# Row-maximum transfers moved from the ACT queue to the sync queue, with the stacking of later groups unrolled and interleaved between them

A Trainium2 kernel in raw Bass, reviewed for correctness before it was run.

## The reference

~~~python
import numpy as np
import jax
import jax.numpy as jnp
def _softmax(x, axis=-1):
    return jax.nn.softmax(x, axis=axis)
def _gelu(x):
    return jax.nn.gelu(x, approximate=True)
def _silu(x):
    return jax.nn.silu(x)
def _sigmoid(x):
    return jax.nn.sigmoid(x)
def _layernorm(x, axis=-1, eps=1e-05):
    m = jnp.mean(x, axis=axis, keepdims=True)
    v = jnp.var(x, axis=axis, keepdims=True)
    return (x - m) / jnp.sqrt(v + eps)
def _scatter_add(tgt, idx, src, axis=0):
    return tgt.at[idx].add(src)
def _segment_sum(src, seg, n):
    return jax.ops.segment_sum(src, seg, n)
kernel_name = 'mk_cond_seq_d2_seqx_r8_2f1e09'
def setup_inputs(seed: int=0):
    np.random.seed(seed)
    _w = jnp.asarray
    def _rec_inputs():
        import jax
        import jax.numpy as jnp
        _rk = jax.random.key(seed)
        x = -0.0002928 + 1 * jax.random.normal(jax.random.fold_in(_rk, 1), (16, 128, 128), jnp.float32)
        _lenS = 128 - jax.random.randint(jax.random.fold_in(_rk, 7), (16,), 0, max(1, 128 // 4) + 1, jnp.int32)
        _lenS2 = 128 - jax.random.randint(jax.random.fold_in(_rk, 8), (16,), 0, max(1, 128 // 4) + 1, jnp.int32)
        cond_1024 = 0.000887014 + 1.03683 * jax.random.normal(jax.random.fold_in(_rk, 11), (16, 128), jnp.float32)
        _validS = jnp.arange(128)[None, :] < _lenS[:, None]
        _validS2 = jnp.arange(128)[None, :] < _lenS2[:, None]
        _causal = jnp.tril(jnp.ones((128, 128), dtype=bool))
        mask_BxS_bf0 = jnp.logical_not(jnp.ones((16, 128), dtype=bool))
        mask_BxSxSx11_ik0 = jnp.where(jnp.ones((16, 128, 128, 11), dtype=bool), 0, 1).astype(jnp.int32)
        return (x, cond_1024, mask_BxS_bf0, mask_BxSxSx11_ik0)
    x, cond_1024, mask_BxS_bf0, mask_BxSxSx11_ik0 = _rec_inputs()
    def _L0_cond_setup():
        import math
        import jax, jax.numpy as jnp
        import numpy as np
        H = 128
        NH = 16
        HD = H // NH
        CD = 128
        MLP = 512
        EPS = 1e-05
        def _layernorm(x):
            mu = jnp.mean(x, axis=-1, keepdims=True)
            var = jnp.var(x, axis=-1, keepdims=True)
            return (x - mu) * jax.lax.rsqrt(var + EPS)
        def _adaln(x, cond, W, b):
            ss = cond @ W.T + b
            scale, shift = jnp.split(ss, 2, axis=-1)
            return _layernorm(x) * (1.0 + scale[:, None, :]) + shift[:, None, :]
        key = jax.random.key(seed)
        ks = jax.random.split(key, 16)
        s = 0.02
        inp = {'x': jax.random.normal(ks[0], (2, 256, H), jnp.float32), 'cond': jax.random.normal(ks[1], (2, CD), jnp.float32), 'key_padding_mask': jnp.zeros((2, 256), dtype=bool), 'w_adaln1': jax.random.normal(ks[2], (2 * H, CD), jnp.float32) * s, 'b_adaln1': jnp.zeros((2 * H,), jnp.float32), 'w_adaln2': jax.random.normal(ks[3], (2 * H, CD), jnp.float32) * s, 'b_adaln2': jnp.zeros((2 * H,), jnp.float32), 'wq': jax.random.normal(ks[4], (H, H), jnp.float32) * s, 'bq': jnp.zeros((H,), jnp.float32), 'wk': jax.random.normal(ks[5], (H, H), jnp.float32) * s, 'bk': jnp.zeros((H,), jnp.float32), 'wv': jax.random.normal(ks[6], (H, H), jnp.float32) * s, 'bv': jnp.zeros((H,), jnp.float32), 'wo': jax.random.normal(ks[7], (H, H), jnp.float32) * s, 'bo': jnp.zeros((H,), jnp.float32), 'w1': jax.random.normal(ks[8], (MLP, H), jnp.float32) * s, 'b1': jnp.zeros((MLP,), jnp.float32), 'w2': jax.random.normal(ks[9], (H, MLP), jnp.float32) * s, 'b2': jnp.zeros((H,), jnp.float32)}
        return inp
    _L0_cond_all = _L0_cond_setup()
    _L0_cond_in = {k: v for k, v in _L0_cond_all.items() if k in ('w_adaln1', 'b_adaln1', 'w_adaln2', 'b_adaln2', 'wq', 'bq', 'wk', 'bk', 'wv', 'bv', 'wo', 'bo', 'w1', 'b1', 'w2', 'b2')}
    del _L0_cond_all
    def _L1_cond_setup():
        import jax, jax.numpy as jnp
        import numpy as np
        NONGT = 20
        H = 16
        NEG = -9000000000000000.0
        def _gat_attention(self_feat, cond_adj, label_bias, Wq, bq, Wk, bk, Wout, bout):
            B, N, F = self_feat.shape
            ng = min(NONGT, N)
            dh = F // H
            kv = self_feat[:, :ng]
            qh = (self_feat @ Wq.T + bq).reshape(B, N, H, dh)
            kh = (kv @ Wk.T + bk).reshape(B, ng, H, dh)
            aff = jnp.einsum('bnhd,bmhd->bnhm', qh, kh) * (1.0 / np.sqrt(dh))
            mask = cond_adj[:, :, None, :] > 0
            aff = jnp.where(mask, aff, NEG) + label_bias[:, :, None, :]
            w = jax.nn.softmax(aff, axis=-1)
            out_t = jnp.einsum('bnhm,bmf->bnhf', w, kv)
            out = jnp.einsum('bnhf,hgf->bnhg', out_t, Wout) + bout.reshape(H, F // H)
            return out.reshape(B, N, F)
        def _forward(v, q, adj, W_self, b_self, w_bias, b_bias, Wq, bq, Wk, bk, Wout, bout):
            adj_f = adj.astype(jnp.float32)
            exp_v = v
            row_zero = exp_v.sum(-1) == 0
            q_exp = jnp.where(row_zero[..., None], 0.0, q[:, None, :])
            vcq = jnp.concatenate([exp_v, q_exp], axis=-1)
            self_feat = vcq @ W_self.T + b_self
            output = self_feat
            for d in range(2):
                A = adj_f if d == 0 else jnp.swapaxes(adj_f, 1, 2)
                A = A[:, :, :NONGT, :]
                cond = A.sum(-1)
                vb = A @ w_bias + b_bias
                output = output + _gat_attention(self_feat, cond, vb, Wq[d], bq[d], Wk[d], bk[d], Wout[d], bout[d])
            rel = jax.nn.relu(output)
            return exp_v + rel
        key = jax.random.key(seed)
        ks = jax.random.split(key, 8)
        B, N, L, F, Q = (32, 36, 11, 128, 128)
        IN = F + Q
        s = 0.02
        return {'v': jax.random.normal(ks[0], (B, N, F), jnp.float32), 'q': jax.random.normal(ks[1], (B, Q), jnp.float32), 'adj': jax.random.randint(ks[2], (B, N, N, L), 0, 2, jnp.int32), 'W_self': jax.random.normal(ks[3], (F, IN), jnp.float32) * s, 'b_self': jnp.zeros((F,), jnp.float32), 'w_bias': jax.random.normal(ks[4], (L,), jnp.float32) * s, 'b_bias': jnp.zeros((), jnp.float32), 'Wq': jax.random.normal(ks[5], (2, F, F), jnp.float32) * s, 'bq': jnp.zeros((2, F), jnp.float32), 'Wk': jax.random.normal(ks[6], (2, F, F), jnp.float32) * s, 'bk': jnp.zeros((2, F), jnp.float32), 'Wout': jax.random.normal(ks[7], (2, H, F // H, F), jnp.float32) * s, 'bout': jnp.zeros((2, F), jnp.float32)}
    _L1_cond_all = _L1_cond_setup()
    _L1_cond_in = {k: v for k, v in _L1_cond_all.items() if k in ('W_self', 'b_self', 'w_bias', 'b_bias', 'Wq', 'bq', 'Wk', 'bk', 'Wout', 'bout')}
    del _L1_cond_all
    return {'x': x, 'cond_1024': cond_1024, 'mask_BxS_bf0': mask_BxS_bf0, 'mask_BxSxSx11_ik0': mask_BxSxSx11_ik0, 'L0_cond_w_adaln1': _L0_cond_in['w_adaln1'], 'L0_cond_b_adaln1': _L0_cond_in['b_adaln1'], 'L0_cond_w_adaln2': _L0_cond_in['w_adaln2'], 'L0_cond_b_adaln2': _L0_cond_in['b_adaln2'], 'L0_cond_wq': _L0_cond_in['wq'], 'L0_cond_bq': _L0_cond_in['bq'], 'L0_cond_wk': _L0_cond_in['wk'], 'L0_cond_bk': _L0_cond_in['bk'], 'L0_cond_wv': _L0_cond_in['wv'], 'L0_cond_bv': _L0_cond_in['bv'], 'L0_cond_wo': _L0_cond_in['wo'], 'L0_cond_bo': _L0_cond_in['bo'], 'L0_cond_w1': _L0_cond_in['w1'], 'L0_cond_b1': _L0_cond_in['b1'], 'L0_cond_w2': _L0_cond_in['w2'], 'L0_cond_b2': _L0_cond_in['b2'], 'L1_cond_W_self': _L1_cond_in['W_self'], 'L1_cond_b_self': _L1_cond_in['b_self'], 'L1_cond_w_bias': _L1_cond_in['w_bias'], 'L1_cond_b_bias': _L1_cond_in['b_bias'], 'L1_cond_Wq': _L1_cond_in['Wq'], 'L1_cond_bq': _L1_cond_in['bq'], 'L1_cond_Wk': _L1_cond_in['Wk'], 'L1_cond_bk': _L1_cond_in['bk'], 'L1_cond_Wout': _L1_cond_in['Wout'], 'L1_cond_bout': _L1_cond_in['bout']}
def reference(x, cond_1024, mask_BxS_bf0, mask_BxSxSx11_ik0, L0_cond_w_adaln1, L0_cond_b_adaln1, L0_cond_w_adaln2, L0_cond_b_adaln2, L0_cond_wq, L0_cond_bq, L0_cond_wk, L0_cond_bk, L0_cond_wv, L0_cond_bv, L0_cond_wo, L0_cond_bo, L0_cond_w1, L0_cond_b1, L0_cond_w2, L0_cond_b2, L1_cond_W_self, L1_cond_b_self, L1_cond_w_bias, L1_cond_b_bias, L1_cond_Wq, L1_cond_bq, L1_cond_Wk, L1_cond_bk, L1_cond_Wout, L1_cond_bout):
    import jax
    import jax.numpy as jnp
    def _L0_cond_ref(x, cond, key_padding_mask, w_adaln1, b_adaln1, w_adaln2, b_adaln2, wq, bq, wk, bk, wv, bv, wo, bo, w1, b1, w2, b2):
        import math
        import jax, jax.numpy as jnp
        import numpy as np
        H = 128
        NH = 16
        HD = H // NH
        CD = 128
        MLP = 512
        EPS = 1e-05
        def _layernorm(x):
            mu = jnp.mean(x, axis=-1, keepdims=True)
            var = jnp.var(x, axis=-1, keepdims=True)
            return (x - mu) * jax.lax.rsqrt(var + EPS)
        def _adaln(x, cond, W, b):
            ss = cond @ W.T + b
            scale, shift = jnp.split(ss, 2, axis=-1)
            return _layernorm(x) * (1.0 + scale[:, None, :]) + shift[:, None, :]
        B, L, D = x.shape
        normed = _adaln(x, cond, w_adaln1, b_adaln1)
        q = (normed @ wq.T + bq).reshape(B, L, NH, HD)
        k = (normed @ wk.T + bk).reshape(B, L, NH, HD)
        v = (normed @ wv.T + bv).reshape(B, L, NH, HD)
        scale = math.sqrt(HD)
        scores = jnp.einsum('blhd,bmhd->bhlm', q, k) / scale
        scores = jnp.where(key_padding_mask[:, None, None, :], -jnp.inf, scores)
        attn = jax.nn.softmax(scores, axis=-1)
        attn_out = jnp.einsum('bhlm,bmhd->blhd', attn, v).reshape(B, L, D)
        x = x + attn_out @ wo.T + bo
        normed = _adaln(x, cond, w_adaln2, b_adaln2)
        h = jax.nn.gelu(normed @ w1.T + b1, approximate=False)
        x = x + h @ w2.T + b2
        return x
    def _L1_cond_ref(v, q, adj, W_self, b_self, w_bias, b_bias, Wq, bq, Wk, bk, Wout, bout):
        import jax, jax.numpy as jnp
        import numpy as np
        NONGT = 20
        H = 16
        NEG = -9000000000000000.0
        def _gat_attention(self_feat, cond_adj, label_bias, Wq, bq, Wk, bk, Wout, bout):
            B, N, F = self_feat.shape
            ng = min(NONGT, N)
            dh = F // H
            kv = self_feat[:, :ng]
            qh = (self_feat @ Wq.T + bq).reshape(B, N, H, dh)
            kh = (kv @ Wk.T + bk).reshape(B, ng, H, dh)
            aff = jnp.einsum('bnhd,bmhd->bnhm', qh, kh) * (1.0 / np.sqrt(dh))
            mask = cond_adj[:, :, None, :] > 0
            aff = jnp.where(mask, aff, NEG) + label_bias[:, :, None, :]
            w = jax.nn.softmax(aff, axis=-1)
            out_t = jnp.einsum('bnhm,bmf->bnhf', w, kv)
            out = jnp.einsum('bnhf,hgf->bnhg', out_t, Wout) + bout.reshape(H, F // H)
            return out.reshape(B, N, F)
        def _forward(v, q, adj, W_self, b_self, w_bias, b_bias, Wq, bq, Wk, bk, Wout, bout):
            adj_f = adj.astype(jnp.float32)
            exp_v = v
            row_zero = exp_v.sum(-1) == 0
            q_exp = jnp.where(row_zero[..., None], 0.0, q[:, None, :])
            vcq = jnp.concatenate([exp_v, q_exp], axis=-1)
            self_feat = vcq @ W_self.T + b_self
            output = self_feat
            for d in range(2):
                A = adj_f if d == 0 else jnp.swapaxes(adj_f, 1, 2)
                A = A[:, :, :NONGT, :]
                cond = A.sum(-1)
                vb = A @ w_bias + b_bias
                output = output + _gat_attention(self_feat, cond, vb, Wq[d], bq[d], Wk[d], bk[d], Wout[d], bout[d])
            rel = jax.nn.relu(output)
            return exp_v + rel
        return _forward(v, q, adj, W_self, b_self, w_bias, b_bias, Wq, bq, Wk, bk, Wout, bout)
    x = _L0_cond_ref(x, cond_1024, mask_BxS_bf0, L0_cond_w_adaln1, L0_cond_b_adaln1, L0_cond_w_adaln2, L0_cond_b_adaln2, L0_cond_wq, L0_cond_bq, L0_cond_wk, L0_cond_bk, L0_cond_wv, L0_cond_bv, L0_cond_wo, L0_cond_bo, L0_cond_w1, L0_cond_b1, L0_cond_w2, L0_cond_b2)
    x = _L1_cond_ref(x, cond_1024, mask_BxSxSx11_ik0, L1_cond_W_self, L1_cond_b_self, L1_cond_w_bias, L1_cond_b_bias, L1_cond_Wq, L1_cond_bq, L1_cond_Wk, L1_cond_bk, L1_cond_Wout, L1_cond_bout)
    return x
_drawn_inputs = setup_inputs
def setup_inputs(seed=0):
    import zlib
    import numpy as np
    out = dict(_drawn_inputs(seed))
    spreads = {'L0_cond_b_adaln1': (0.0, 0.8),
     'L0_cond_b_adaln2': (0.0, 0.8),
     'L0_cond_bq': (0.0, 0.8),
     'L0_cond_bk': (0.0, 0.8),
     'L0_cond_bv': (0.0, 0.395),
     'L0_cond_bo': (0.0, 0.1),
     'L0_cond_b1': (0.0, 0.341),
     'L0_cond_b2': (0.0, 0.1),
     'L1_cond_b_self': (0.0, 0.1),
     'L1_cond_bq': (0.0, 0.1),
     'L1_cond_bk': (0.0, 0.1),
     'L1_cond_bout': (0.0, 0.1)}
    factors = {'L0_cond_w_adaln1': 4.967,
     'L0_cond_w_adaln2': 3.371,
     'L0_cond_wq': 8.0,
     'L0_cond_wk': 8.0,
     'L0_cond_wv': 4.218}
    for name, (base, spread) in spreads.items():
        noise = np.random.default_rng([zlib.crc32(name.encode()), seed]).standard_normal(out[name].shape)
        drawn = base * np.exp(spread * noise) if base else spread * noise
        out[name] = jnp.asarray(drawn.astype(out[name].dtype))
    for name, factor in factors.items():
        out[name] = (out[name] * factor).astype(out[name].dtype)
    return out
~~~

## The kernel before

This version passed the check below.

Parts that the change does not touch are left out, as marked.

~~~python
from contextlib import ExitStack
import numpy as np
import concourse.bass as bass
from concourse import mybir
ALU = mybir.AluOpType
ACT = mybir.ActivationFunctionType
AX = mybir.AxisListType
F32 = mybir.dt.float32
BF16 = mybir.dt.bfloat16
I32 = mybir.dt.int32
U8 = mybir.dt.uint8
P = 128
B = 16
NH = 16
HD = 8
MC = 4
GB = 4
NG = B // GB
GT = GB * P
M = 20
L = 11
HC = 6
CHUNK_HEAD = (0, 6, 10)
CHUNK_NEW = (0, 0, 2)
ROWS = HC * M
QK_SCALE = float(1.0 / np.sqrt(HD))
EPS = 1e-5
NEG = -9000000000000000.0
MASKED = -1e30
NP = NH // 2
Q_PARTS = (0, 0, 1, 1, 0, 2)
K_PARTS = (0, 1, 0, 1, 2, 0)
ROW_MASK = len(Q_PARTS) * 2 * HD
ROW_NEGMAX = ROW_MASK + 1
ROWS_S = ROW_NEGMAX
ROWS_ST = ROW_NEGMAX + 6
N_STACK = 3 * len(Q_PARTS) + 1
W_NAMES = (("wq", P), ("wk", P), ("wv", P), ("wa1", 2 * P), ("cond", B), ("wa2", 2 * P), ("ws", 2 * P),
           ("wo", P), ("w1", MC * P), ("w2", MC * P), ("gq", 2 * P), ("gk", 2 * P), ("gout", 6 * HC * HD))
W_AT = {}
# ... lines 41 to 44 left out
W_COLS = _n
W_FIRST = W_AT["wo"]
V_NAMES = (("bq", 1), ("bk", 1), ("bv", 1), ("bo", 0), ("ba1", 2), ("ba2", 2), ("bself", 1), ("b1", MC),
           ("b2", 1), ("gbq", 2), ("gbk", 2), ("gbout", 2))
V_AT = {}
# ... lines 50 to 53 left out
V_COLS = _n
def build(nc, x, wall, vecs, bo_row, edge_w, mask_cols, mask_row, adj, out):
    with ExitStack() as ctx:
        def sb(name, shape, dt=F32):
            return ctx.enter_context(nc.sbuf_tensor(name, shape, dt))
        def sem(name):
            return ctx.enter_context(nc.semaphore(name))
        psum = ctx.enter_context(nc.psum_tensor("psum", [P, 8, 512], F32))
# ... lines 62 to 66 left out
        mask_r = sb("mask_r", [1, B * P], U8)
        mask_neg = sb("mask_neg", [1, B * P], BF16)
        keep = sb("keep", [P, B])
        ident = sb("ident", [P, P])
# ... lines 71 to 84 left out
        v_aug = v_mem[:].rearrange("p (b h d) -> p b h d", b=B, h=NH)
        parts = sb("parts", [P, 3, 2, B * P], BF16)
        attn_all = sb("attn_all", [P, B, P])
        sfT_all = v_mem[:, 0:B * P]
# ... lines 89 to 92 left out
        rstd = sb("rstd", [P, GB])
        norm_mem = sb("norm_mem", [P, 2 * GT])
        split_mem = sb("split_mem", [P, 4 * GT])
        xn = norm_mem[:, 0:GT].rearrange("p (b d) -> p b d", b=GB)
        nT = norm_mem[:, GT:2 * GT]
        qk32 = split_mem[:, 0:2 * GT].rearrange("p (s t) -> p s t", s=2)
        rest = split_mem[:, 2 * GT:4 * GT].rearrange("p (s t) -> p s t", s=2)
        QSIDE, KSIDE = 2 * NP * GT, 2 * NH * GT
        stack_mem = sb("stack_mem", [P, QSIDE + KSIDE], BF16)
        q_all, k_all = stack_mem[:, 0:QSIDE], stack_mem[:, QSIDE:QSIDE + KSIDE]
        q_stack = q_all.rearrange("r (g p j t) -> r g p j t", g=2, p=NP, j=GB)
        k_stack = k_all.rearrange("r (g p s j t) -> r g p s j t", g=2, p=NP, s=2, j=GB)
        late_mem = stack_mem[:].bitcast(F32)
        row_max = sb("row_max", [P, NH])
# ... lines 107 to 109 left out
        pair_max, pair_rest = (t[:].rearrange("q (p s) -> q p s", s=2) for t in (row_max, neg_rest))
        neg_rows = sb("neg_rows", [3 * NH, 2, P], BF16)
        probs_mem = sb("probs_mem", [P, 4 * 512])
        probsT = probs_mem[:].rearrange("p (c t) -> p c t", c=4)
        v_fixed = sb("v_fixed", [P, GB, NH, HD + 1])
        o_rows = norm_mem[:].rearrange("p (j t) -> p j t", j=2)
        den_inv = sb("den_inv", [P, NH])
        attn_g, x_bo, x1, xn2 = (split_mem[:, n * GT:(n + 1) * GT].rearrange("p (b d) -> p b d", b=GB)
                                 for n in range(4))
        attnT = norm_mem[:, 0:GT]
        n2T = norm_mem[:, GT:2 * GT]
        x1T_all = late_mem[:, 0:B * P]
        feat_all = late_mem[:, B * P:3 * B * P].rearrange("p (a t) -> p a t", a=2)
        hT = probs_mem[:].rearrange("p (c t) -> p c t", c=MC)
        nonzero = sb("nonzero", [B, GT])
        adj_int = sb("adj_int", [P, B * M * L], I32)
        adj_f = sb("adj_f", [P, B * M * L])
# ... lines 127 to 129 left out
        HM = NH * M
# ... lines 131 to 148 left out
        names = """x_first_loaded vec_loaded x_loaded edge_added bout_made feat_ready bq_made w_loaded wrest_loaded small_loaded ones_made ident_made ident_bf_made masks_made
            head_mask_a chunk_mask_a chunk_mask_b batch_mask_a batch_mask_b keep_made mask_neg_made bias_made condT_in ada_ready ada_done qvec_ready bank6_read
            k_zeroed stack_in stack_ones_in v_fixed_in
            ln1_stats ln1_mv ln1_eps ln1_rstd xn_ready xT_ready nT_ready q_ready k_ready v_ready qk_copied v_done
            keep_col split_hi split_r split_mid split_done
            s_ready max_done neg_zeroed neg_hi neg_r neg_mid neg_done neg_turned neg_copied st_ready exp_done pv_done
            o_zeroed o_copied o_turned den_done norm_done
            attn_g_ready attn_turned attnT_ready wo_ready x_bo_ready x1_ready ln2_stats ln2_mv ln2_eps ln2_rstd
            xn2_ready x1_turned xn2_turned x1T_ready n2T_ready h_ready gelu_ready y_ready x2T_ready rowsum_ready
            nonzero_ready sf_ready sfT_done
            adj0_loaded adj1_loaded adj_cast edge_prod edge_bias_done edge_sum_done edge_keep_done edge_neg_done edge_mb_done
            gq_ready gk_ready gqT_done kblk_done aff_ready aff_masked aff_biased aff_maxed aff_centred gw_ready
            gw_turned gwT_done feat_copied key_feat_copied vb_ready vblk_done gpv_ready fT_ready gden_done
            gnorm_done gsum_done gpre_done y_done""".split()
        s = {n: sem(n) for n in names}
        negmax_in = [sem(f"negmax_in{j}") for j in range(GB)]
        out_done = [sem(f"out_done{j}") for j in range(GB)]
        def W(name, n=P, at=0):
            return w[:, W_AT[name] + at:W_AT[name] + at + n]
        def V(name, n=1, at=0):
            return vec[:, V_AT[name] + at:V_AT[name] + at + n]
        def bank(k):
            return psum[:, k, :]
        def group(t, g):
            return t[:, bass.ts(g, GT)]
        def known(b):
            return isinstance(b, int)
        def reuse(eng, semaphore, value, b, first):
            if not known(b) or b >= first:
                eng.wait_ge(semaphore, value)
        block = ctx.enter_context(nc.Block())
        @block.sync
        def _(sp):
            sp.dma_start(x_all[:, 0:GB, :], x[0:GB].rearrange("b t d -> t b d")).then_inc(s["x_first_loaded"], 16)
            sp.dma_start(w[:, 0:W_FIRST], wall[:, 0:W_FIRST]).then_inc(s["w_loaded"], 16)
            sp.dma_start(x_all[:, GB:, :], x[GB:].rearrange("b t d -> t b d")).then_inc(s["x_loaded"], 16)
            sp.dma_start(adj_int[:], adj[0]).then_inc(s["adj0_loaded"], 16)
            sp.dma_start(w[:, W_FIRST:], wall[:, W_FIRST:]).then_inc(s["wrest_loaded"], 16)
            sp.wait_ge(s["ones_made"], 1)
            sp.wait_ge(s["k_zeroed"], 2)
            sp.dma_start(q_all[ROW_MASK:ROW_MASK + 1].rearrange("r (a t) -> r a t", t=B * P),
                         ones_bf[0:1].unsqueeze(1).to_broadcast([1, QSIDE // (B * P), B * P])).then_inc(s["stack_ones_in"], 16)
            for n in range(2):
                row = ROW_NEGMAX + 3 * n
                sp.dma_start(k_stack[row:row + 3, :, :, n].rearrange("r g p j t -> r (g p) (j t)"),
                             ones_bf[0:3, 0:GT].unsqueeze(1).to_broadcast([3, 2 * NP, GT])).then_inc(s["stack_ones_in"], 16)
            sp.wait_ge(s["mask_neg_made"], 1)
            def stack(g, turn):
                sp.wait_ge(s["split_done"], g + 1)
                reuse(sp, s["stack_in"], 16 * N_STACK * g, g, 1)
                reuse(sp, s["st_ready"], 4 * GB * (g - 1), g, 2)
                for n, part in enumerate(Q_PARTS):
                    sp.dma_start(q_stack[2 * n * HD:2 * (n + 1) * HD, turn].rearrange("r p j t -> r p (j t)"),
                                 parts[:, part, 0, bass.ts(g, GT)]).then_inc(s["stack_in"], 16)
                for n, part in enumerate(K_PARTS):
                    for i in range(2):
                        row = (2 * n + i) * HD
                        sp.dma_start(k_stack[row:row + HD, turn, :, i].rearrange("r p j t -> r p (j t)"),
                                     parts[i * P // 2:(i + 1) * P // 2, part, 1, bass.ts(g, GT)]).then_inc(s["stack_in"], 16)
                sp.dma_start(k_stack[ROW_MASK:ROW_MASK + 1, turn].rearrange("r p s j t -> r (p s) (j t)"),
                             group(mask_neg, g).unsqueeze(1).to_broadcast([1, NH, GT])).then_inc(s["stack_in"], 16)
            stack(0, 0)
            stack(1, 1)
            with sp.Fori(1, NG // 2) as pair:
                stack(2 * pair, 0)
                stack(2 * pair + 1, 1)
            with sp.Fori(0, NG) as g:
                for j in range(GB):
                    b = GB * g + j
                    sp.wait_ge(s["y_done"], b + 1)
                    sp.dma_start(out[bass.ds(b, 1)].rearrange("b t d -> t b d"), y_all[:, bass.ds(b, 1), :]).then_inc(out_done[j], 16)
            for j in range(GB):
                sp.wait_ge(out_done[j], 16 * NG)
        @block.gpsimd
        def _(pool):
            nc.gpsimd.memset(minus_half[:], -0.5).then_inc(s["masks_made"], 1)
            nc.gpsimd.memset(ident[:], 0.0).then_inc(s["ident_made"], 1)
            pool.wait_ge(s["ident_made"], 1)
            nc.gpsimd.affine_select(out=ident[:], in_=ident[:], compare_op=ALU.not_equal, fill=1.0, base=0,
                                    pattern=[[-1, P]], channel_multiplier=1).then_inc(s["ident_made"], 1)
            pool.wait_ge(s["ident_made"], 2)
            nc.gpsimd.tensor_copy(ident_bf[:], ident[:]).then_inc(s["ident_bf_made"], 1)
            nc.gpsimd.memset(ones_bf, 1.0).then_inc(s["ones_made"], 1)
            nc.gpsimd.memset(neg_all[:], 0.0).then_inc(s["neg_zeroed"], 1)
            pool.wait_ge(s["masks_made"], 1)
            def rstd_of(eps_sem, rstd_sem, g):
                pool.wait_ge(eps_sem, g + 1)
                nc.gpsimd.tensor_tensor(rstd[:], var_eps[:], minus_half[:], ALU.pow).then_inc(rstd_sem, 1)
            def split_low(g):
                mid, lo = (parts[:, n, :, bass.ts(g, GT)] for n in (1, 2))
                pool.wait_ge(s["split_mid"], g + 1)
                nc.gpsimd.tensor_tensor(lo, rest, mid, ALU.subtract).then_inc(s["split_done"], 1)
            rstd_of(s["ln1_eps"], s["ln1_rstd"], 0)
            nc.gpsimd.memset(k_all[:, KSIDE // 2:].bitcast(F32), 0.0).then_inc(s["k_zeroed"], 1)
            with pool.Fori(0, NG - 1) as g:
                rstd_of(s["ln1_eps"], s["ln1_rstd"], g + 1)
                split_low(g)
            split_low(NG - 1)
            pool.wait_ge(s["keep_made"], 1)
            nc.gpsimd.tensor_copy(v_aug[:, :, :, HD], keep[:].unsqueeze(2).to_broadcast([P, B, NH])).then_inc(
                s["keep_col"], 1)
            nc.gpsimd.memset(head_mask[:], 1.0).then_inc(s["head_mask_a"], 1)
            nc.gpsimd.memset(chunk_mask[:], 1.0).then_inc(s["chunk_mask_a"], 1)
            pool.wait_ge(s["stack_ones_in"], 16 * 3)
            nc.gpsimd.memset(batch_mask[:], 1.0).then_inc(s["batch_mask_a"], 1)
            nc.gpsimd.memset(ones_col[:], 1.0).then_inc(s["masks_made"], 1)
            def band(t, sem_a, width, pattern):
                pool.wait_ge(sem_a, 1)
                lo = [[-width * n if n else 0, c] for n, c in pattern]
                nc.gpsimd.affine_select(out=t, in_=t, compare_op=ALU.is_ge, fill=0.0, base=0,
                                        pattern=lo, channel_multiplier=1).then_inc(sem_a, 1)
                pool.wait_ge(sem_a, 2)
                hi = [[width * n if n else 0, c] for n, c in pattern]
                nc.gpsimd.affine_select(out=t, in_=t, compare_op=ALU.is_ge, fill=0.0, base=width - 1,
                                        pattern=hi, channel_multiplier=-1).then_inc(s["masks_made"], 1)
# ... lines 264 to 267 left out
            for j in range(2):
                nc.gpsimd.tensor_copy(
                    v_blocks[:, j, :, :, HD],
                    chunk_mask[:].rearrange("p (h d) -> p h d", h=HC)[:, :, 0].unsqueeze(1).to_broadcast([ROWS, 6, HC])
                ).then_inc(s["masks_made"], 1)
            labels = adj_int[:].bitcast(F32).rearrange("p (e l) -> p e l", l=L)
# ... lines 274 to 287 left out
            for d in range(2):
# ... lines 289 to 292 left out
                pool.wait_ge(s["adj_cast"], d + 1)
                nc.gpsimd.tensor_tensor(terms, labels, edge_all[:, 0:L].unsqueeze(1).to_broadcast([P, B * M, L]),
                                        ALU.mult).then_inc(s["edge_prod"], 1)
                pool.wait_ge(s["edge_prod"], d + 1)
# ... lines 297 to 299 left out
            def copy_attn(g):
                pool.wait_ge(s["norm_done"], B)
                reuse(pool, s["attn_turned"], g, g, 1)
                nc.gpsimd.tensor_copy(attn_g, attn_all[:, bass.ts(g, GB), :]).then_inc(s["attn_g_ready"], 1)
            def add_bo(g):
                reuse(pool, s["x1_ready"], g, g, 1)
                nc.gpsimd.tensor_tensor(x_bo, x_all[:, bass.ts(g, GB), :],
                                        bo_all[:].unsqueeze(1).to_broadcast([P, GB, P]), ALU.add).then_inc(s["x_bo_ready"], 1)
            def add_bout(g):
                pool.wait_ge(s["bank6_read"], g + 2)
                nc.gpsimd.tensor_tensor(feat_all[:, 1, bass.ts(g, GT)], group(sfT_all, g), bout_sum[:].to_broadcast([P, GT]),
                                        ALU.add).then_inc(s["feat_ready"], 1)
            pool.wait_ge(s["bout_made"], 1)
# ... lines 313 to 316 left out
            add_bo(1)
            with pool.Fori(0, NG - 2) as g:
                copy_attn(g + 2)
                rstd_of(s["ln2_eps"], s["ln2_rstd"], g + 1)
# ... lines 321 to 325 left out
            def add_bias(b, j):
                pool.wait_ge(s["aff_masked"], b + 1)
                reuse(pool, s["aff_maxed"], b - 1, b, 2)
                mb = edge_bias[:, :, bass.ds(b * M, M)]
                for d in range(2):
                    nc.gpsimd.tensor_tensor(
                        aff_b[:, j % 2, d, :].rearrange("p (h m) -> p h m", h=NH), aff[:, j % 2, d, :].rearrange("p (h m) -> p h m", h=NH),
                        mb[:, d, :].unsqueeze(1).to_broadcast([P, NH, M]), ALU.add).then_inc(s["aff_biased"], 1)
            def centre(b, j):
                pool.wait_ge(s["aff_maxed"], b + 1)
                reuse(pool, s["gw_ready"], b - 1, b, 2)
                nc.gpsimd.tensor_tensor(
                    aff_c[:, j % 2].rearrange("p d (h m) -> p (d h) m", h=NH), aff_b[:, j % 2].rearrange("p d (h m) -> p (d h) m", h=NH),
                    aff_max[:, j % 2].rearrange("p d h -> p (d h)").unsqueeze(2).to_broadcast([P, 2 * NH, M]),
                    ALU.subtract).then_inc(s["aff_centred"], 1)
            def sum_directions(b, j):
# ... lines 342 to 353 left out
            for j in range(2 * GB):
                pool_step(j // GB, j % GB)
            with pool.Fori(2, NG) as g:
                for j in range(GB):
                    pool_step(g, j)
# ... lines 359 to 361 left out
        def _(act):
            act.dma_start(vec[:], vecs).then_inc(s["vec_loaded"], 16)
            act.dma_start(mask_c[:], mask_cols).then_inc(s["small_loaded"], 16)
            act.dma_start(mask_r[:], mask_row).then_inc(s["small_loaded"], 16)
            act.dma_start(bo_all[:], bo_row.to_broadcast([P, P])).then_inc(s["small_loaded"], 16)
            act.dma_start(edge_all[:], edge_w.to_broadcast([P, L + 1])).then_inc(s["small_loaded"], 16)
            act.wait_ge(s["vec_loaded"], 16)
            nc.scalar.activation(bq_scaled[:], V("bq"), ACT.Copy, scale=QK_SCALE).then_inc(s["bq_made"], 1)
            act.wait_ge(s["bq_made"], 1)
            act.wait_ge(s["ada_done"], 4)
            act.wait_ge(s["keep_made"], 1)
            def project_in(g):
                act.wait_ge(s["xT_ready"], g + 1)
                for j in range(GB):
                    nc.scalar.activation(nT[:, bass.ts(j, P)], psum[:, 0, bass.ts(j, P)], ACT.Identity,
                                         scale=ada[:, 0, bass.ds(g * GB + j, 1)],
                                         bias=ada[:, 1, bass.ds(g * GB + j, 1)]).then_inc(s["nT_ready"], 1)
                act.wait_ge(s["q_ready"], g + 1)
                reuse(act, s["split_r"], g, g, 1)
                nc.scalar.activation(qk32[:, 0, :], bank(1), ACT.Identity, scale=QK_SCALE, bias=bq_scaled[:]).then_inc(s["qk_copied"], 1)
                act.wait_ge(s["k_ready"], g + 1)
                nc.scalar.activation(qk32[:, 1, :], bank(2), ACT.Identity, bias=V("bk")).then_inc(s["qk_copied"], 1)
                act.wait_ge(s["v_ready"], g + 1)
                for j in range(GB):
                    b = g * GB + j
                    nc.scalar.activation(
                        v_aug[:, bass.ds(b, 1), :, 0:HD].rearrange("p b h d -> p (b h) d"),
                        psum[:, 3, bass.ts(j, P)].rearrange("p (h d) -> p h d", h=NH), ACT.Copy,
                        scale=keep[:, bass.ds(b, 1)]).then_inc(s["v_done"], 1)
            project_in(0)
            with act.Fori(1, NG) as g:
                project_in(g)
            def fix_values(b, j):
                reuse(act, s["pv_done"], 4 * (b - GB) + 4, b, GB)
                act.wait_ge(s["v_done"], B)
                act.wait_ge(s["keep_col"], 1)
                nc.scalar.copy(v_fixed[:, j], v_aug[:, bass.ds(b, 1)].rearrange("p b h d -> p (b h) d")).then_inc(
                    s["v_fixed_in"], 1)
            def exp(b, c):
                quad = 4 * b + c
                act.wait_ge(s["st_ready"], quad + 1)
                reuse(act, s["pv_done"], quad - 3, b, 1)
                nc.scalar.activation(probsT[:, c, :], bank(6 + c % 2), ACT.Exp).then_inc(s["exp_done"], 1)
            def copy_negmax(g, j):
                b = GB * g + j
                act.wait_ge(s["neg_turned"], b + 1)
                if not known(g) or b >= 2:
                    act.wait_ge(negmax_in[(j - 2) % GB], 16 * (g + (j >= 2)))
                nc.scalar.copy(neg_rows[:, j % 2, :], bank(1)[0:3 * NH, 0:P // 2].bitcast(BF16)).then_inc(s["neg_copied"], 1)
                act.wait_ge(s["neg_copied"], b + 1)
                act.dma_start(q_stack[ROW_NEGMAX:ROW_NEGMAX + 6, bass.ds(g & 1, 1), :, j, :].rearrange("r g p t -> r (g p) t"), neg_rows[:, j % 2, :]).then_inc(negmax_in[j], 16)
            def copy_values(b, j):
                act.wait_ge(s["pv_done"], 4 * b + 4)
                reuse(act, s["o_turned"], b - 1, b, 2)
                nc.scalar.copy(o_rows[:, j % 2, :], bank(3 * (j % 2))).then_inc(s["o_copied"], 1)
            def act_step(g, j):
                b = GB * g + j
                if not known(g) or 2 <= b < B + 2:
                    exp(b - 2, 0)
                    exp(b - 2, 1)
                if not known(g) or 3 <= b < B + 3:
                    copy_values(b - 3, (j - 3) % GB)
                if not known(g) or 1 <= b <= B:
                    fix_values(b - 1, (j - 1) % GB)
                    copy_negmax(g - (j == 0), (j - 1) % GB)
                if not known(g) or 2 <= b < B + 2:
                    exp(b - 2, 2)
                    exp(b - 2, 3)
            for j in range(GB):
                act_step(0, j)
            with act.Fori(1, NG) as g:
                for j in range(GB):
                    act_step(g, j)
            for j in range(3):
                act_step(NG, j)
            def modulate(g):
                act.wait_ge(s["xn2_turned"], g + 1)
                reuse(act, s["h_ready"], MC * g, g, 1)
                for j in range(GB):
                    nc.scalar.activation(n2T[:, bass.ts(j, P)], psum[:, 3, bass.ts(j, P)], ACT.Identity,
                                         scale=ada[:, 2, bass.ds(g * GB + j, 1)],
                                         bias=ada[:, 3, bass.ds(g * GB + j, 1)]).then_inc(s["n2T_ready"], 1)
            def gelu(g, c):
                act.wait_ge(s["h_ready"], MC * g + c + 1)
                nc.scalar.activation(hT[:, c, :], bank(4 + c % 2), ACT.Gelu, bias=V("b1", 1, c)).then_inc(s["gelu_ready"], 1)
            def self_features(g):
                act.wait_ge(s["sf_ready"], g + 1)
                nc.scalar.activation(group(sfT_all, g), bank(6), ACT.Identity, bias=V("bself")).then_inc(s["bank6_read"], 1)
            modulate(0)
            with act.Fori(0, NG - 1) as g:
                for c in range(MC):
                    gelu(g, c)
                modulate(g + 1)
                self_features(g)
            for c in range(MC):
                gelu(NG - 1, c)
# ... lines 458 to 467 left out
            def copies(b, j):
                reuse(act, s["fT_ready"], b - GB + 1, b, GB)
                nc.scalar.copy(feat[:, j], feat_all[:, :, bass.ts(b, P)]).then_inc(s["feat_copied"], 1)
                reuse(act, s["vb_ready"], b - GB + 1, b, GB)
                nc.scalar.copy(key_feat[:, j], sfT_all[:, bass.ds(b * P, M)].unsqueeze(1).to_broadcast([P, HC, M])
                                      ).then_inc(s["key_feat_copied"], 1)
            def graph_exp(b, j):
# ... lines 475 to 497 left out
            for j in range(GB):
                graph_act_step(0, j)
            with act.Fori(1, NG - 1) as g:
                for j in range(GB):
                    graph_act_step(g, j)
# ... lines 503 to 505 left out
        def _(dve):
# ... lines 507 to 519 left out
            def batch_of_x(g, j):
                return x_all[:, bass.ds(g * GB + j, 1), :].rearrange("p b d -> p (b d)")
            def ln1(g):
                dve.wait_ge(*((s["x_loaded"], 16) if not known(g) else (s["x_first_loaded"], 16)))
                layer_stats(lambda j: batch_of_x(g, j), s["ln1_stats"], s["ln1_mv"], s["ln1_eps"], g)
                dve.wait_ge(s["ln1_rstd"], g + 1)
                reuse(dve, s["xT_ready"], g, g, 1)
                normalise(xn, lambda j: batch_of_x(g, j), s["xn_ready"])
            def split_high(g):
                dve.wait_ge(s["qk_copied"], 2 * g + 2)
                part = [parts[:, n, :, bass.ts(g, GT)] for n in range(3)]
                nc.vector.tensor_copy(part[0], qk32).then_inc(s["split_hi"], 1)
                dve.wait_ge(s["split_hi"], g + 1)
                reuse(dve, s["split_done"], g, g, 1)
                nc.vector.tensor_tensor(rest, qk32, part[0], ALU.subtract).then_inc(s["split_r"], 1)
                dve.wait_ge(s["split_r"], g + 1)
                nc.vector.tensor_copy(part[1], rest).then_inc(s["split_mid"], 1)
            ln1(0)
            nc.vector.memset(k_all[:, 0:KSIDE // 2].bitcast(F32), 0.0).then_inc(s["k_zeroed"], 1)
            dve.wait_ge(s["vec_loaded"], 16)
            dve.wait_ge(s["ada_ready"], 4)
            for n, name in enumerate(("ba1", "ba1", "ba2", "ba2")):
                nc.vector.tensor_scalar(ada[:, n, :], bank(7)[:, n * B:(n + 1) * B], V(name, 1, n % 2), 1.0 - n % 2,
                                        ALU.add, ALU.add).then_inc(s["ada_done"], 1)
# ... lines 544 to 546 left out
            nc.vector.tensor_scalar(keep[:], mask_c[:], -1.0, 1.0, ALU.mult, ALU.add).then_inc(s["keep_made"], 1)
            nc.vector.tensor_scalar(mask_neg[:], mask_r[:], MASKED, None, ALU.mult).then_inc(s["mask_neg_made"], 1)
            nc.vector.tensor_scalar(gbq_scaled[:], V("gbq", 2), QK_SCALE, None, ALU.mult).then_inc(s["bias_made"], 1)
            nc.vector.tensor_scalar(bout_sum[:], V("gbout", 1, 0), V("gbout", 1, 1), None, ALU.add).then_inc(s["bout_made"], 1)
            with dve.Fori(0, NG - 1) as g:
                ln1(g + 1)
                split_high(g)
# ... lines 554 to 570 left out
            def attn_normalise(b):
# ... lines 572 to 574 left out
                dve.wait_ge(s["den_done"], b + 1)
                nc.vector.tensor_tensor(attn_all[:, bass.ds(b, 1), :].rearrange("p b (h d) -> p (b h) d", h=NH), o[:, :, 0:HD],
                                        den_inv[:].unsqueeze(2).to_broadcast([P, NH, HD]), ALU.mult).then_inc(
                                            s["norm_done"], 1)
            def dve_step(g, j):
# ... lines 580 to 591 left out
            for j in range(GB):
                dve_step(0, j)
            with dve.Fori(1, NG) as g:
                for j in range(GB):
                    dve_step(g, j)
# ... lines 597 to 613 left out
            def copy_x1T(g):
                dve.wait_ge(s["x1_turned"], g + 1)
                nc.vector.tensor_scalar(group(x1T_all, g), bank(2), V("b2"), None, ALU.add).then_inc(s["x1T_ready"], 1)
            def x2(g):
                dve.wait_ge(s["y_ready"], g + 1)
                dve.wait_ge(s["x1T_ready"], g + 1)
                nc.vector.tensor_tensor(feat_all[:, 0, bass.ts(g, GT)], bank(6), group(x1T_all, g), ALU.add).then_inc(
                    s["x2T_ready"], 1)
            def nonzero_rows(g):
                dve.wait_ge(s["rowsum_ready"], g + 1)
                nc.vector.scalar_tensor_tensor(nonzero[:], psum[0:B, 7, :], 0.0, group(batch_mask, g), ALU.not_equal,
                                               ALU.mult).then_inc(s["nonzero_ready"], 1)
            attn_out(0)
            x1_and_norm(0)
            copy_x1T(0)
            with dve.Fori(0, NG - 1) as g:
                attn_out(g + 1)
                x1_and_norm(g + 1)
# ... lines 632 to 643 left out
            def key_blocks(b, j):
                dve.wait_ge(s["gqT_done"], 4 * b + 4)
                reuse(dve, s["aff_ready"], b - GB + 1, b, GB)
                nc.vector.tensor_tensor(
                    k_blocks[:, j].rearrange("p d (h m) -> p d h m", h=NH),
                    gkT[:, j].unsqueeze(2).to_broadcast([P, 2, NH, M]),
                    head_mask[:].unsqueeze(1).unsqueeze(3).to_broadcast([P, 2, NH, M]), ALU.mult).then_inc(s["kblk_done"], 1)
            def mask_aff(b, j):
                dve.wait_ge(s["aff_ready"], b + 1)
                reuse(dve, s["aff_biased"], 2 * (b - 2) + 2, b, 2)
                nc.vector.tensor_tensor(
                    aff[:, j % 2].rearrange("p d (h m) -> p d h m", h=NH),
                    psum[:, 6:8, 0:NH * M].rearrange("p d (h m) -> p d h m", h=NH),
                    edge_keep[:, :, bass.ds(b * M, M)].unsqueeze(2).to_broadcast([P, 2, NH, M]), ALU.mult
                ).then_inc(s["aff_masked"], 1)
            def max_aff(b, j):
# ... lines 660 to 663 left out
            def value_blocks(b, j):
                dve.wait_ge(s["vb_ready"], b + 1)
                reuse(dve, s["gpv_ready"], b - 1, b, 2)
                nc.vector.tensor_tensor(
                    v_blocks[:, j % 2, :, :, 0:HD], psum[0:ROWS, 2, 0:6 * HC * HD].rearrange("p (k h d) -> p k h d", k=6, h=HC),
                    chunk_mask[:].rearrange("p (h d) -> p h d", h=HC).unsqueeze(1).to_broadcast([ROWS, 6, HC, HD]), ALU.mult
                ).then_inc(s["vblk_done"], 1)
            def graph_normalise(b, j):
# ... lines 672 to 676 left out
                nc.vector.tensor_tensor(gout_d[:, j % 2].rearrange("p d (h e) -> p (d h) e", h=NH), o[:, :, 0:HD],
                                        gden_inv[:].unsqueeze(2).to_broadcast([P, 2 * NH, HD]), ALU.mult).then_inc(
                                            s["gnorm_done"], 1)
            def finish(b, j):
# ... lines 681 to 683 left out
                dve.wait_ge(s["gpre_done"], b + 1)
                nc.vector.scalar_tensor_tensor(y_all[:, bass.ds(b, 1), :].rearrange("p b d -> p (b d)"), g_pre[:], 0.0, bank(1)[:, 0:P], ALU.max, ALU.add).then_inc(
                    s["y_done"], 1)
            def graph_dve_step(g, j):
# ... lines 688 to 702 left out
            for j in range(2 * GB):
                graph_dve_step(j // GB, j % GB)
            with dve.Fori(2, NG - 1) as g:
                for j in range(GB):
                    graph_dve_step(g, j)
# ... lines 708 to 710 left out
        def _(pe):
# ... lines 712 to 731 left out
            project_in(0)
            with pe.Fori(1, NG) as g:
                project_in(g)
            def queries(rows, slot, j, pair):
                return q_stack[0:rows, bass.ds(slot, 1), pair, j, :].rearrange("r g t -> r (g t)")
            def scores(g, j, c):
                quad = 4 * (GB * g + j) + c
                if c == 0 and j == 0:
                    pe.wait_ge(s["stack_in"], 16 * N_STACK * (g + 1))
                reuse(pe, s["max_done"], quad - 1, quad, 2)
                for n in range(2):
                    keys = k_stack[0:ROWS_S, bass.ds(g & 1, 1), 2 * c + n, :, j, :].rearrange("r g s t -> r (g s) t")
                    t = mm(bank(4 + c % 2)[:, 2 * n * P:2 * (n + 1) * P].rearrange("q (s t) -> q s t", s=2),
                           queries(ROWS_S, g & 1, j, 2 * c + n), keys)
                t.then_inc(s["s_ready"], 1)
            def turn_negmax(b):
                pe.wait_ge(s["neg_done"], b + 1)
                reuse(pe, s["neg_copied"], b, b, 1)
                nc.tensor.transpose(bank(1)[:, 0:P // 2].bitcast(BF16), neg_all[:], ident_bf[:]).then_inc(s["neg_turned"], 1)
            def scores_T(g, j, c):
                quad = 4 * (GB * g + j) + c
                if c == 0:
                    pe.wait_ge(negmax_in[j], 16 * (g + 1))
                reuse(pe, s["exp_done"], quad - 1, quad, 2)
                for n in range(4):
                    pair = 2 * c + n // 2
                    keys = k_stack[0:ROWS_ST, bass.ds(g % 2, 1), pair, n % 2, j, :].rearrange("r g t -> r (g t)")
                    t = mm(bank(6 + c % 2)[:, n * P:(n + 1) * P], keys, queries(ROWS_ST, g % 2, j, pair))
                t.then_inc(s["st_ready"], 1)
            def weighted_values(b, j, c):
                pe.wait_ge(s["exp_done"], 4 * b + c + 1)
# ... lines 763 to 775 left out
            def pe_step(g, j):
                b = GB * g + j
                for c in range(4):
# ... lines 779 to 784 left out
                    if c == 0:
                        if not known(g) or 3 <= b < B + 3:
                            weighted_values(b - 3, (j - 3) % GB, 3)
                    elif not known(g) or 2 <= b < B + 2:
                        weighted_values(b - 2, (j - 2) % GB, c - 1)
                if not known(g) or 3 <= b < B + 3:
# ... lines 791 to 794 left out
            for j in range(GB):
                pe_step(0, j)
            with pe.Fori(1, NG) as g:
                for j in range(GB):
                    pe_step(g, j)
# ... lines 800 to 802 left out
            pe.wait_ge(s["norm_done"], B)
            pe.wait_ge(s["neg_copied"], B)
            pe.wait_ge(s["max_done"], 4 * B)
            pe.wait_ge(s["exp_done"], 4 * B)
# ... lines 807 to 831 left out
            def hidden(g, c):
                if c == 0:
                    pe.wait_ge(s["n2T_ready"], GB * g + GB)
                elif c >= 2:
                    pe.wait_ge(s["gelu_ready"], MC * g + c - 1)
                mm(bank(4 + c % 2), W("w1", P, c * P), n2T).then_inc(s["h_ready"], 1)
# ... lines 838 to 843 left out
            def self_features(g):
                pe.wait_ge(s["x2T_ready"], g + 1)
                mm(psum[0:B, 7, :], ones_col[:], feat_all[:, 0, bass.ts(g, GT)]).then_inc(s["rowsum_ready"], 1)
                mm(bank(6), W("ws"), feat_all[:, 0, bass.ts(g, GT)], stop=False)
                pe.wait_ge(s["nonzero_ready"], g + 1)
                mm(bank(6), q_vec[:], nonzero[:], start=False).then_inc(s["sf_ready"], 1)
# ... lines 850 to 852 left out
            turn_xn2(0)
            with pe.Fori(0, NG - 1) as g:
                turn_attn(g + 1)
                hidden(g, 0)
# ... lines 857 to 875 left out
            def queries_and_keys(b):
                reuse(pe, s["gqT_done"], 4 * b, b, 1)
                for d in range(2):
                    mm(bank(0)[:, d * P:(d + 1) * P], W("gq", P, d * P), sfT_all[:, bass.ts(b, P)])
                for d in range(2):
                    t = mm(bank(0)[:, 2 * P + d * M:2 * P + (d + 1) * M], W("gk", P, d * P), sfT_all[:, bass.ds(b * P, M)])
# ... lines 882 to 944 left out
def kernel(**inputs):
# ... lines 946 to 981 left out
    for name in arrays:
        v = arrays[name] = np.ascontiguousarray(arrays[name])
        args.append(nc.dram_tensor(f"in_{name}", v.shape, mybir.dt.from_np(v.dtype), kind="ExternalInput").ap())
    out = nc.dram_tensor("out_y", (B, P, P), F32, kind="ExternalOutput").ap()
# ... lines 986 to 989 left out
~~~

## The change

ScalarE should not spend its time waiting for its own copy and then issuing a DMA for every batch. The transfer of the negated row maxima into `q_stack` therefore moves to the sync engine, which waits on `neg_copied` and issues it there. The stacking of groups 2 and 3 is unrolled in Python and cut into three slices placed between these transfers, so that the small latency-critical DMAs are not held behind a whole group's stack. Semaphores, destinations and counts stay as they were.

~~~diff
--- before.py
+++ after.py
@@ -192,27 +192,46 @@
                 row = ROW_NEGMAX + 3 * n
                 sp.dma_start(k_stack[row:row + 3, :, :, n].rearrange("r g p j t -> r (g p) (j t)"),
                              ones_bf[0:3, 0:GT].unsqueeze(1).to_broadcast([3, 2 * NP, GT])).then_inc(s["stack_ones_in"], 16)
             sp.wait_ge(s["mask_neg_made"], 1)
-            def stack(g, turn):
-                sp.wait_ge(s["split_done"], g + 1)
-                reuse(sp, s["stack_in"], 16 * N_STACK * g, g, 1)
-                reuse(sp, s["st_ready"], 4 * GB * (g - 1), g, 2)
-                for n, part in enumerate(Q_PARTS):
-                    sp.dma_start(q_stack[2 * n * HD:2 * (n + 1) * HD, turn].rearrange("r p j t -> r p (j t)"),
-                                 parts[:, part, 0, bass.ts(g, GT)]).then_inc(s["stack_in"], 16)
-                for n, part in enumerate(K_PARTS):
-                    for i in range(2):
-                        row = (2 * n + i) * HD
-                        sp.dma_start(k_stack[row:row + HD, turn, :, i].rearrange("r p j t -> r p (j t)"),
-                                     parts[i * P // 2:(i + 1) * P // 2, part, 1, bass.ts(g, GT)]).then_inc(s["stack_in"], 16)
-                sp.dma_start(k_stack[ROW_MASK:ROW_MASK + 1, turn].rearrange("r p s j t -> r (p s) (j t)"),
-                             group(mask_neg, g).unsqueeze(1).to_broadcast([1, NH, GT])).then_inc(s["stack_in"], 16)
-            stack(0, 0)
-            stack(1, 1)
-            with sp.Fori(1, NG // 2) as pair:
-                stack(2 * pair, 0)
-                stack(2 * pair + 1, 1)
+            def stack(g, rows):
+                turn = g % 2
+                if rows.start == 0:
+                    sp.wait_ge(s["split_done"], g + 1)
+                    if g >= 1:
+                        sp.wait_ge(s["stack_in"], 16 * N_STACK * g)
+                    if g >= 2:
+                        sp.wait_ge(s["st_ready"], 4 * GB * (g - 1))
+                for n in rows:
+                    slot, i = divmod(n, 3)
+                    row = (2 * slot + i - 1) * HD
+                    if slot == len(Q_PARTS):
+                        sp.dma_start(k_stack[ROW_MASK:ROW_MASK + 1, turn].rearrange("r p s j t -> r (p s) (j t)"),
+                                     group(mask_neg, g).unsqueeze(1).to_broadcast([1, NH, GT])).then_inc(s["stack_in"], 16)
+                    elif i == 0:
+                        sp.dma_start(q_stack[row + HD:row + 3 * HD, turn].rearrange("r p j t -> r p (j t)"),
+                                     parts[:, Q_PARTS[slot], 0, bass.ts(g, GT)]).then_inc(s["stack_in"], 16)
+                    else:
+                        half = (i - 1) * P // 2
+                        sp.dma_start(k_stack[row:row + HD, turn, :, i - 1].rearrange("r p j t -> r p (j t)"),
+                                     parts[half:half + P // 2, K_PARTS[slot], 1, bass.ts(g, GT)]).then_inc(s["stack_in"], 16)
+            def negmax(g, j):
+                sp.wait_ge(s["neg_copied"], GB * g + j + 1)
+                sp.dma_start(q_stack[ROW_NEGMAX:ROW_NEGMAX + 6, g % 2, :, j, :], neg_rows[:, j % 2, :]).then_inc(negmax_in[j], 16)
+            stack(0, range(N_STACK))
+            stack(1, range(N_STACK))
+            for g in range(NG):
+                ahead = 1 <= g < NG - 1
+                negmax(g, 0)
+                if ahead:
+                    stack(g + 1, range(4))
+                negmax(g, 1)
+                if ahead:
+                    stack(g + 1, range(4, 8))
+                negmax(g, 2)
+                if ahead:
+                    stack(g + 1, range(8, N_STACK))
+                negmax(g, 3)
             with sp.Fori(0, NG) as g:
                 for j in range(GB):
                     b = GB * g + j
                     sp.wait_ge(s["y_done"], b + 1)
@@ -407,10 +426,8 @@
                 act.wait_ge(s["neg_turned"], b + 1)
                 if not known(g) or b >= 2:
                     act.wait_ge(negmax_in[(j - 2) % GB], 16 * (g + (j >= 2)))
                 nc.scalar.copy(neg_rows[:, j % 2, :], bank(1)[0:3 * NH, 0:P // 2].bitcast(BF16)).then_inc(s["neg_copied"], 1)
-                act.wait_ge(s["neg_copied"], b + 1)
-                act.dma_start(q_stack[ROW_NEGMAX:ROW_NEGMAX + 6, bass.ds(g & 1, 1), :, j, :].rearrange("r g p t -> r (g p) t"), neg_rows[:, j % 2, :]).then_inc(negmax_in[j], 16)
             def copy_values(b, j):
                 act.wait_ge(s["pv_done"], 4 * b + 4)
                 reuse(act, s["o_turned"], b - 1, b, 2)
                 nc.scalar.copy(o_rows[:, j % 2, :], bank(3 * (j % 2))).then_inc(s["o_copied"], 1)
~~~

## The check

The check is the build for the chip, then a run in the instruction-level simulator with its race detector on. The run must end, and the outputs must be finite and agree with the reference within bounds. The ways it can end:

A. it passes
B. a data race: two accesses to the same memory (SBUF, PSUM or DRAM) that nothing orders, a PSUM bank conflict among them
C. a semaphore race: a wait that different increments can meet, or an increment or clear that is not ordered with a wait and can change what the wait sees
D. deadlock or hang: instructions wait on each other for ever, whether the build finds the cycle, the simulator stops, or the run times out
E. NaN or inf turns up in an output or on the way
F. wrong values: finite, but they differ from the reference by more than the check allows
G. a read of memory that was never written or still holds another tile's data, or an access out of bounds
H. the build refuses the kernel: no space, an operand or instruction that the hardware rules do not allow, or a check of the builder such as low-precision accumulation
I. the chip stops the program with an error

## The review, before the run

**Deadlock on the sync queue (largest risk).** One in-order stream now holds both the stacks and the negmax transfers, so each wait must be met without anything later in that stream.
- `stack(0)` and `stack(1)` need only `split_done` 1 and 2 plus their own `stack_in`. `split_done` comes from the projection phase, which runs before attention.
- After `negmax(1,0)` (batch 4), `stack(2, range(4))` waits `st_ready >= 16`, the last `scores_T` of batch 3. That needs `negmax_in[3] >= 16`, issued in trip g=0, and exps up to `exp(3,1)`, which `act_step` places before `copy_negmax` of batch 4. Batch 5's transfer is not needed.
- After `negmax(2,0)` (batch 8), `stack(3, range(4))` waits `st_ready >= 32`, the end of batch 7. Batch 7's transfer is `negmax(1,3)`, already issued.
- PE blocks at `scores(2,0,0)` until `stack_in >= 16*19*3`. The last slice of `stack(2)` follows `negmax(1,2)` (batch 6), whose copy is in `act_step` 7. Batch 7's negmax comes after the slice, and its copy is in `act_step` 8. The same holds for group 3 with batches 10 and 11.
- This assumes the omitted lines of `pe_step` turn batch b-1 and run `scores_T` for b-2. The visible `weighted_values(b - 2, ...)`, `exp(b - 2, ...)` and `copy_negmax` of b-1 all agree.

**`neg_rows` (two slots).** ACT writes and the SP DMA reads after `sp.wait_ge(s["neg_copied"], GB * g + j + 1)`. ACT is the only incrementer, once per batch in order, so b+1 means batch b is in. Overwriting waits `negmax_in[(j - 2) % GB]` at `16 * (g + (j >= 2))`: batch 4 waits `negmax_in[2] >= 16` and batch 10 waits `negmax_in[0] >= 48`. Both name the DMA of two batches earlier. Removing ACT's own `neg_copied` wait loses nothing, since ACT never reads `neg_rows` otherwise and its overwrite waits for the SP DMA, which itself waited for `neg_copied`.

**`q_stack` negmax rows.** The write for (g, j) replaces that of (g-2, j). SP has itself waited `st_ready >= 16*(g-1)` in `stack(g)` before any `negmax(g, *)` with g >= 2, so the readers are finished. The earlier DMA is complete because `scores_T` waited on it.

**`q_stack`/`k_stack` rows 0 to 96.** Slices 4–7 and 8–18 carry no wait, but they follow slice 0–3 in program order and inherit its waits. While `stack(2)` fills turn 0, `negmax(1, *)` writes turn 1, so they do not overlap.

**Semaphore counts.** `stack_in` gets 19 increments of 16 per group: 4+4+11 or 19. Each group begins after `16 * N_STACK * g`, so PE's wait for one group cannot be met by the next group's DMAs. `negmax_in[j]` gets four increments of 16. Consecutive ones are ordered through ACT's reuse wait and the next `neg_copied`.

**Index arithmetic.** `divmod(n, 3)` gives slot and i. For i=0, `row + HD` is `2*slot*HD`, 16 rows as before. For i=1 and 2 the row is `(2*slot+i-1)*HD`, with `half` 0 or 64. n=18 gives slot 6, the mask row. Part choices and turn `g % 2` match the old code.

**DMA shapes.** `q_stack[..., g % 2, :, j, :]` is [6, 8, 128], the shape the old rearrange gave, and the [48, 128] source is unchanged. The old `act_step(0, j)` already issued it with static indices. SP and ACT are both hardware-DGE issuers, so the queue change adds no restriction.

**Other hazards.** `parts` is never reused, and `split_done >= g+1` covers every slice. The bank 1 handoff between `turn_negmax` and the copy still uses `neg_turned` and `neg_copied`. The later aliasing of `stack_mem` as `late_mem` starts behind PE's waits on all `scores_T`. The output loop on SP starts only after the last negmax issue. Arithmetic is untouched.

**Least trust:** the `st_ready` wait at the head of `stack(g + 1, range(4))`, which now stands in front of the next negmax transfers. The numbers above close it.

Chances: A 91%, B 3%, C 1%, D 3%, E 0.3%, F 0.7%, G 0.3%, H 0.5%, I 0.2%.
Forecast: A.

## The result

The version passed the check.

## Which parts matter

Each of these was run through the same check:

- the change without its part at lines 196 to 214 (from `def stack(g, turn):`) of the kernel before: deadlocked ("DeadlockException: Deadlock detected! / simulate(): machine quiescent with 24 timeline(s) still parked — deadlock: /   core 0 I-112: parked on SemWait { wait: SyncWait { sync_type: semaphore, id: 157, ant_name: Some("st_ready"), wait_mode: sem_ge_imm, wait_value: Some(16), wait_reg: None }, receive_overhead_ns: 0 }")
- the change without its part at lines 411 to 412 (from `act.wait_ge(s["neg_copied"], b + 1)`) of the kernel before: failed with a data race ("RaceCondition: Single-core race (core 0) / WRITE(stack_mem) without proper synchronization with prior op WRITE(stack_mem) that updates negmax_in0 to 16, but this WRITE only waited on negmax_in0 >= 0. Both are SDMA packets (numbered per (queue, engine) ring, over the whole run, in the order their producers registered them): prior is packets on HWDGE queue of SP (qSPDynamicHW) engines 0,1,2,3,4,5 (#46 on engine 0); current is packets on HWDGE queue of Activation (qActDynamicHW) engines 0,1,2,3,4,5 (#5 on engine 0): different DMA queues, and nothing but a w")

## Why

The change moves one DMA per batch from ACT to SP and cuts the stacking of groups 2 and 3 into slices placed between those DMAs. Four things keep it right.

**One issuer for each row-maximum transfer.** SP issues it in `negmax`, and the two lines at the end of ACT's `copy_negmax` are gone. The two part-out runs decide this.
- With the ACT lines kept, both queues write the same rows. The detector reports "WRITE(stack_mem) without proper synchronization with prior op WRITE(stack_mem)", with SP's queue as prior and ACT's as current.
- With the ACT lines gone and the old `stack` code kept, nobody issues the transfer. In code order, PE's `scores_T` waits `negmax_in[j]` and only then increments `st_ready`. SP's old pair loop waits `st_ready` at 4·4·(2−1) = 16 for group 2. No instruction increments `negmax_in`, so PE never reaches its increment.
- The one parked timeline shown, of 24, waits on `st_ready` with value 16. Of the waits printed, SP's fits. ACT's `exp(3, 3)` also asks for 16, but ACT would stop first at `exp(0, 0)`, which asks for 1.

**SP's order has no cycle.** SP issues `negmax(0, 0)` to `negmax(0, 3)` and `negmax(1, 0)` before it meets the `st_ready` wait of `stack(2, range(4))`.
- That wait needs batch 3's last `scores_T`. It needs `negmax_in[3]` at 16, from `negmax(0, 3)`, and `exp_done` at 14, from `exp(3, 1)`. In `act_step`, `exp(3, 1)` stands before batch 4's `copy_negmax`.
- Group 3 repeats this with 32 and `negmax(1, 3)`.
- Putting the stacking of group 2 before `negmax(0, 3)` would close a cycle: SP would wait for `st_ready`, and PE for a transfer further down SP's stream. Not run.

**Reuse of `neg_rows`.** SP reads a slot only after `sp.wait_ge(s["neg_copied"], GB * g + j + 1)`. ACT overwrites it only after the `negmax_in` wait for the transfer two batches back: 16 on `negmax_in[2]` for batch 4, 48 on `negmax_in[0]` for batch 10. Dropping SP's wait would let the DMA read a slot while ACT fills it. Not run.

**Reuse of the `q_stack` rows, and the counts.** `negmax(2, j)` overwrites group 0's rows. `stack(2)` sits earlier in SP's stream and has waited `st_ready >= 16`, so their readers are done. The slices 4, 4 and 11 add up to `N_STACK` = 19, so `stack_in` grows by 304 per group, and each later group starts only after the previous total. A second DMA on `negmax_in[0]` (batch 4) cannot overlap the first: SP's wait for `neg_copied >= 5` follows ACT's copy for batch 2, which waited `negmax_in[0] >= 16`.

**Not settled.** No run moves a slice. PE waits for the whole of `stack(g + 1)` before that group's first `scores`. Whether the last slice could stand after `negmax(g, 3)` depends on the order inside `pe_step`, lines left out above. Neither part-out run tests that placement, and no timing is shown.

## On a chip

The code waits on full semaphore counts for every transfer it moved. This matters because the Trainium skill ("DMA: Bandwidth & Descriptors") says that completion is not in order per issuing engine and that only the full 16 means all data has landed. Whether the move saves time on a chip is open: that page says SP and ACT transfers share the same 16 DMA engines, so issuing from several engines saves only issue time; the change also drops ACT's wait for its own copy, and nothing shown measures either.

## The review in hindsight

The forecast was right. The deciding step was to work out the `st_ready` wait that now stands in front of later negmax transfers in SP's stream: "`stack(2, range(4))` waits `st_ready >= 16`, the last `scores_T` of batch 3", then its needs back to `negmax_in[3]` and `exp(3,1)`. Both were found earlier in their own streams, so that wait closes no cycle in the printed code.

The review also closed the handoff from ACT to SP through `neg_copied` and the return path through `negmax_in`. It did not state separately that there must be exactly one issuer, which is what both part-out runs exercise. The diff answers it at once, since the DMA is added on SP and removed on ACT.

The claim about the last slice rested on the order inside `pe_step`, and the review marked it openly as an assumption supported by the visible calls around it. The pass agrees with it but does not test it. No real flaw is found.

## What to carry to other kernels

When a DMA moves to another engine's queue, check that the old issue is gone and the new one present: here the run with both raced, and the run with neither of them deadlocked. Then list the new queue's stream in order and, for each wait, find the increment that meets it and make sure its causes do not stand later in that stream. Carry over the wait that covered the producer's data, and check that the buffer's next writer still waits for the transfer's full count.
